# A change to a kernel

A Trainium2 kernel in raw Bass. Each change is traced through the code before it is run; then its result is given, and at the end why.

## The inputs

From the reference program:

~~~python
kernel_name = 'mk_dlrm_tower_d1_rec_r8_39d510'
~~~

The reference program's inputs, by name, type and shape:

~~~text
r_dense_features: float32 [512, 128]
ids: int32 [512, 26]
tbl_0: float32 [1250, 128]
tbl_1: float32 [1000, 128]
tbl_2: float32 [1000, 128]
tbl_3: float32 [125000, 128]
tbl_4: float32 [1250, 128]
tbl_5: float32 [12500, 128]
tbl_6: float32 [1250, 128]
tbl_7: float32 [12500, 128]
tbl_8: float32 [1250, 128]
tbl_9: float32 [1250, 128]
tbl_10: float32 [1250, 128]
tbl_11: float32 [1250, 128]
tbl_12: float32 [1000, 128]
tbl_13: float32 [1000, 128]
tbl_14: float32 [1000, 128]
tbl_15: float32 [12500, 128]
tbl_16: float32 [1250, 128]
tbl_17: float32 [1250, 128]
tbl_18: float32 [1000, 128]
tbl_19: float32 [1000, 128]
tbl_20: float32 [1250, 128]
tbl_21: float32 [12500, 128]
tbl_22: float32 [12500, 128]
tbl_23: float32 [12500, 128]
tbl_24: float32 [1000, 128]
tbl_25: float32 [1000, 128]
W_top1: float32 [607, 512]
b_top1: float32 [512]
W_top2: float32 [512, 256]
b_top2: float32 [256]
W_top3: float32 [256, 1]
~~~

## The kernel

This version passes the check below.

~~~python
from contextlib import ExitStack
import concourse.bass as bass
from concourse import mybir
F32 = mybir.dt.float32
F32R = mybir.dt.float32r
I32 = mybir.dt.int32
U32 = mybir.dt.uint32
ALU = mybir.AluOpType
ACT = mybir.ActivationFunctionType
def bass_dlrm_tower(nc, ids, dense, tables, small_ids, small_tables, w1_pairs, w1_dense, w2, params, out):
    P = 128
    B, D = dense.shape
    NT = len(tables)
    NL = len(small_tables)
    F = NT + NL + 1
    TILES = B // P
    SLOT = 32
    NS = P // SLOT
    NQ = P // NS
    HALF = (F - 1) // 2
    KP = w1_pairs.shape[0]
    NKP = w1_pairs.shape[1]
    H1 = w1_pairs.shape[2]
    H2 = w2.shape[2]
    J1, J2 = H1 // P, H2 // P
    GF = 4
    groups = [list(range(a, min(a + GF, NT))) for a in range(0, NT, GF)]
    NG = len(groups)
    QC = 8
    NCH = NQ // QC
    QB = 4
    KR = 125
    LK = [tbl.shape[0] // KR for tbl in small_tables]
    LKMAX = max(LK)
    RAW, OH = 3, 8
    WARM = 14
    assert LK[0] - 1 <= OH
    assert all(k * KR == tbl.shape[0] for k, tbl in zip(LK, small_tables))
    def onehots_before(i):
        return sum(k - 1 for k in LK[:i])
    with ExitStack() as ctx:
        def sb(name, shape, dt=F32):
            return ctx.enter_context(nc.sbuf_tensor(name, shape, dt))
        def psum(name, shape):
            return ctx.enter_context(nc.psum_tensor(name, shape, F32))
        def sem(name):
            return ctx.enter_context(nc.semaphore(name))
        ids_sb = sb("ids_sb", [P, TILES, NT], I32)
        x_sb = sb("x_sb", [P, TILES, D])
        rows = sb("rows", [P, 2, NT, D])
        small_ids_sb = sb("small_ids_sb", [P, RAW, B], I32)
        table_sb = sb("table_sb", [P, RAW, LKMAX, D])
        table_hi = sb("table_hi", [P, 2, LKMAX, D], F32R)
        table_lo = sb("table_lo", [P, 2, LKMAX, D], F32R)
        onehot = sb("onehot", [P, OH, B], F32R)
        distance = sb("distance", [P, B])
        onehot_act = sb("onehot_act", [P, 2, B], F32R)
        neg_row_no = sb("neg_row_no", [P, len(set(LK)), LKMAX])
        one = sb("one", [P, 1])
        row_no_i = sb("row_no_i", [P, len(set(LK)), LKMAX], I32)
        row_no = sb("row_no", [P, len(set(LK)), LKMAX])
        ident = sb("ident", [P, P])
        featT = sb("featT", [P, TILES, NQ, NS, SLOT])
        xT = sb("xT", [P, TILES, P])
        gram = sb("gram", [P, 2, NQ, F])
        gramT = sb("gramT", [P, 2, F + HALF, SLOT])
        pairs = sb("pairs", [P, 2, F, HALF])
        pairsT = sb("pairsT", [P, 2, NKP, P])
        w1p_sb = sb("w1p_sb", [P, NKP, H1])
        w1d_sb = sb("w1d_sb", [P, 2, H1])
        w1x = sb("w1x", [P, H1])
        w2_sb = sb("w2_sb", [P, J1, H2])
        par_sb = sb("par_sb", [P, J1 + J2 + J2])
        h1T = sb("h1T", [P, 2, J1, P])
        h2T = sb("h2T", [P, 2, J2, P])
        y_sb = sb("y_sb", [1, P, TILES])
        tr_ps = psum("tr_ps", [P, 2, GF, P])
        gram_ps = psum("gram_ps", [P, 2, 2, 512])
        mlp_ps = psum("mlp_ps", [P, 2, 512])
        ids_in, x_in, w1p_in, w1d_in, w2_in, par_in = map(sem, (
            "ids_in", "x_in", "w1p_in", "w1d_in", "w2_in", "par_in"))
        rows_in = [[sem(f"rows_in_{t}_{g}") for g in range(NG)] for t in range(TILES)]
        ident_zero, ident_ready, pad_zero = sem("ident_zero"), sem("ident_ready"), sem("pad_zero")
        w1x_ready = sem("w1x_ready")
        table_in = [sem(f"table_in_{i}") for i in range(NL)]
        small_ids_in = [sem(f"small_ids_in_{i}") for i in range(NL)]
        iota_done, row_no_ready = sem("iota_done"), sem("row_no_ready")
        hi_ready, lo_ready, onehot_made = sem("hi_ready"), sem("lo_ready"), sem("onehot_made")
        one_ready, distance_made, act_onehot_made = sem("one_ready"), sem("distance_made"), sem("act_onehot_made")
        onehot_used, lookup_stored = sem("onehot_used"), sem("lookup_stored")
        tr_done = sem("tr_done")
        tr_stored = sem("tr_stored")
        gram_done = sem("gram_done")
        diag_act, diag_dve = sem("diag_act"), sem("diag_dve")
        gramT_ready, pairs_ready = sem("gramT_ready"), sem("pairs_ready")
        pairsT_done, pairsT_ready = sem("pairsT_done"), sem("pairsT_ready")
        h1_done, h1_ready = sem("h1_done"), sem("h1_ready")
        h2_done, h2_ready = sem("h2_done"), sem("h2_ready")
        y_done, y_ready, y_out = sem("y_done"), sem("y_ready"), sem("y_out")
        LAST = TILES - 1
        def h1_block(t, j):
            if t == LAST:
                return (tr_ps[:, 0, 0, :], tr_ps[:, 1, 0, :], gram_ps[:, 0, 0, 0:P], gram_ps[:, 0, 1, 0:P])[j]
            return mlp_ps[:, j % 2, (j // 2) * P:(j // 2 + 1) * P]
        def pairs_block(t, c):
            if t == LAST:
                return (mlp_ps[0:KP, 1, 0:P], gram_ps[0:KP, 1, 0, 0:P], gram_ps[0:KP, 1, 1, 0:P])[c]
            return mlp_ps[0:KP, 1, c * P:(c + 1) * P]
        def turn(t, g):
            return 1 + t * NG + g
        slot_ends = {LAST - 2: (NG - 2, NG - 2, NG, NG), LAST - 1: (1, NG - 2, NG - 1, NG)}
        def turns_in(t, slot):
            ends = (0,) + slot_ends.get(t, (NG, NG, NG, NG))
            return [g for g in range(ends[slot], ends[slot + 1]) if t < LAST and turn(t + 1, g) > NL]
        block = ctx.enter_context(nc.Block())
        @block.sync
        def _(sp):
            def small_table(i):
                if i >= RAW:
                    sp.wait_ge(lo_ready, i - RAW + 1)
                    sp.wait_ge(onehot_made, onehots_before(i - RAW + 1))
                    sp.wait_ge(act_onehot_made, i - RAW + 1)
                every = bass.AP(small_ids.tensor, small_ids[i:i + 1, :].offset, [[0, P], [1, B]])
                sp.dma_start(small_ids_sb[:, i % RAW, :], every).then_inc(small_ids_in[i], 16)
                src = small_tables[i].rearrange("(p k) d -> p k d", p=KR)
                for part in (slice(0, KR // 16 * 16), slice(KR // 16 * 16, KR)):
                    sp.dma_start(table_sb[part, i % RAW, 0:LK[i], :], src[part]).then_inc(table_in[i], 16)
            sp.dma_start(ids_sb[:, :, :], ids.rearrange("(p t) f -> p t f", t=TILES)).then_inc(ids_in, 16)
            small_table(0)
            small_table(1)
            sp.dma_start(x_sb[:, :, :], dense.rearrange("(p t) d -> p t d", t=TILES)).then_inc(x_in, 16)
            for i in range(2, NL):
                small_table(i)
            sp.dma_start(par_sb[:, :], params).then_inc(par_in, 16)
            sp.dma_start(w1d_sb[:, :, :], w1_dense).then_inc(w1d_in, 16)
            sp.dma_start(w1p_sb[0:KP, :, :], w1_pairs).then_inc(w1p_in, 16)
            sp.dma_start(w2_sb[:, :, :], w2).then_inc(w2_in, 16)
            sp.wait_ge(y_ready, TILES)
            sp.dma_start(out.rearrange("(a p t) o -> a p (t o)", a=1, t=TILES), y_sb[:, :, :]).then_inc(y_out, 16)
            sp.wait_ge(y_out, 16)
        @block.gpsimd
        def _(pool):
            nc.gpsimd.memset(ident[:, :], 0.0).then_inc(ident_zero, 1)
            pool.wait_ge(ident_zero, 1)
            nc.gpsimd.affine_select(out=ident[:, :], in_=ident[:, :], compare_op=ALU.not_equal, fill=1.0,
                                    base=0, pattern=[[-1, P]], channel_multiplier=1).then_inc(ident_ready, 1)
            for m, n in enumerate(sorted(set(LK))):
                last = nc.gpsimd.iota(row_no_i[:, m, :], pattern=[[1, LKMAX]], base=0, channel_multiplier=n)
            last.then_inc(iota_done, 1)
            pool.wait_ge(ids_in, 16)
            for t in range(TILES):
                for g, fs in enumerate(groups):
                    if t >= 2:
                        pool.wait_ge(tr_done, turn(t - 2, g) + 1)
                    for f in fs:
                        pool.indirect_dma_start(
                            out=rows[:, t % 2, f, :], out_offset=None, in_=tables[f][:, :],
                            in_offset=bass.IndirectOffsetOnAxis(ap=ids_sb[:, t, f:f + 1].bitcast(U32), axis=0),
                        ).then_inc(rows_in[t][g], 16)
        def store_features(copy, t, g, n):
            fs = groups[g]
            src = tr_ps[:, n % 2, 0:len(fs), :].rearrange("d f (s q) -> d f s q", s=NS)
            dst = featT[:, t, :, :, 1 + fs[0]:2 + fs[-1]].rearrange("d q s f -> d f s q")
            return copy(dst, src)
        def store_diagonal(copy, t, c, s):
            src = gram_ps[SLOT * s:SLOT * (s + 1), (t * NCH + c) % 2, :, 0:QB * NS * F]
            src = src.rearrange("p b (q r g) -> p b q r g", q=QB, r=NS)[:, :, :, s, :]
            dst = gram[SLOT * s:SLOT * (s + 1), t % 2, c * QC:(c + 1) * QC, :]
            return copy(dst.rearrange("p (b q) g -> p b q g", q=QB), src)
        @block.scalar
        def _(act):
            def features(t, g):
                n = turn(t, g)
                act.wait_ge(tr_done, n + 1)
                store_features(nc.scalar.copy, t, g, n).then_inc(tr_stored, 1)
            def diagonals(t, c):
                act.wait_ge(gram_done, t * NCH + c + 1)
                if c == 0 and t >= 2:
                    act.wait_ge(gramT_ready, 2 * (t - 1))
                for s in (0, 1):
                    last = store_diagonal(nc.scalar.copy, t, c, s)
                last.then_inc(diag_act, 1)
            def hidden1(t):
                if t >= 2:
                    act.wait_ge(h2_done, J2 * (t - 1))
                for j in range(J1):
                    act.wait_ge(h1_done, t * J1 + j + 1)
                    nc.scalar.activation(h1T[:, t % 2, j, :], h1_block(t, j), ACT.Relu,
                                         bias=par_sb[:, j:j + 1]).then_inc(h1_ready, 1)
            def hidden2(t):
                if t >= 2:
                    act.wait_ge(y_done, t - 1)
                for j in range(J2):
                    act.wait_ge(h2_done, t * J2 + j + 1)
                    nc.scalar.activation(h2T[:, t % 2, j, :], mlp_ps[:, j, 0:P], ACT.Relu,
                                         bias=par_sb[:, J1 + j:J1 + j + 1]).then_inc(h2_ready, 1)
            def result(t):
                act.wait_ge(y_done, t + 1)
                nc.scalar.copy(y_sb[0:1, :, t], mlp_ps[0:1, 0, 0:P]).then_inc(y_ready, 1)
            def high_part(i):
                act.wait_ge(table_in[i], 32)
                if i >= 2:
                    act.wait_ge(onehot_used, onehots_before(i - 1))
                half = LK[i] // 2
                for ks in (slice(0, half), slice(half, LK[i])):
                    nc.scalar.copy(table_hi[0:KR, i % 2, ks, :],
                                   table_sb[0:KR, i % RAW, ks, :]).then_inc(hi_ready, 1)
            def last_onehot(i):
                act.wait_ge(small_ids_in[i], 16)
                k, kind = LK[i] - 1, sorted(set(LK)).index(LK[i])
                if i == 0:
                    act.wait_ge(row_no_ready, 2)
                    act.wait_ge(one_ready, 1)
                else:
                    act.wait_ge(act_onehot_made, i)
                nc.scalar.activation(distance[0:KR, :], small_ids_sb[0:KR, i % RAW, :], ACT.Abs,
                                     bias=neg_row_no[0:KR, kind, k:k + 1]).then_inc(distance_made, 1)
                act.wait_ge(distance_made, i + 1)
                nc.scalar.activation(onehot_act[0:KR, i % 2, :], distance[0:KR, :], ACT.Relu, scale=-1.0,
                                     bias=one[0:KR, :]).then_inc(act_onehot_made, 1)
            def store_lookup(i):
                act.wait_ge(onehot_used, onehots_before(i + 1))
                dst = featT[:, :, :, :, 1 + NT + i].rearrange("d t q s -> d t s q")
                src = gram_ps[:, i % 2, 0, :].rearrange("d (t s q) -> d t s q", t=TILES, s=NS)
                nc.scalar.copy(dst, src).then_inc(lookup_stored, 1)
            high_part(0)
            last_onehot(0)
            for i in range(NL):
                if i + 1 < NL:
                    high_part(i + 1)
                    last_onehot(i + 1)
                store_lookup(i)
                if i == 0:
                    act.wait_ge(tr_done, 1)
                    nc.scalar.copy(featT[:, :, :, :, 0].rearrange("d t q s -> d t s q"),
                                   tr_ps[:, 0, :, :].rearrange("d t (s q) -> d t s q", s=NS))
                    nc.scalar.copy(xT[:, :, :], tr_ps[:, 0, :, :]).then_inc(tr_stored, 1)
                if i > 0:
                    features((i - 1) // NG, (i - 1) % NG)
            features((NL - 1) // NG, (NL - 1) % NG)
            for g in range(NG):
                if turn(0, g) > NL:
                    features(0, g)
            act.wait_ge(par_in, 16)
            for t in range(TILES):
                for c in range(NCH - 1):
                    diagonals(t, c)
                if 1 <= t < LAST:
                    hidden1(t - 1)
                for g in turns_in(t, 0):
                    features(t + 1, g)
                diagonals(t, NCH - 1)
                for g in turns_in(t, 1):
                    features(t + 1, g)
                if t >= 1:
                    hidden2(t - 1)
                for g in turns_in(t, 2):
                    features(t + 1, g)
                if t >= 1:
                    result(t - 1)
                for g in turns_in(t, 3):
                    features(t + 1, g)
                if t == LAST - 1:
                    hidden1(t)
            hidden1(LAST)
            hidden2(LAST)
            result(LAST)
        @block.vector
        def _(dve):
            def diagonals(t, c):
                dve.wait_ge(gram_done, t * NCH + c + 1)
                for s in (2, 3):
                    last = store_diagonal(nc.vector.tensor_copy, t, c, s)
                last.then_inc(diag_dve, 1)
            def arrange_pairs(t):
                dve.wait_ge(diag_dve, NCH * (t + 1))
                dve.wait_ge(diag_act, NCH * (t + 1))
                src = gram[:, t % 2, :, :].rearrange("p q g -> p g q")
                nc.vector.transpose(gramT[:, t % 2, 0:F, :], src).then_inc(gramT_ready, 1)
                dve.wait_ge(gramT_ready, 2 * t + 1)
                if t >= 2:
                    dve.wait_ge(pairsT_done, NKP * (t - 1))
                flat = gramT[:, t % 2, :, :].rearrange("p g f -> p (g f)")
                FC = F // NKP
                for c in range(NKP):
                    if c > 0:
                        dve.wait_ge(gramT_ready, 2 * t + 2)
                    diag = bass.AP(flat.tensor, flat.offset + SLOT + c * FC * (SLOT + 1),
                                   [list(flat.ap[0]), [SLOT + 1, FC], [SLOT, HALF]])
                    nc.vector.tensor_copy(pairs[:, t % 2, c * FC:(c + 1) * FC, :], diag).then_inc(pairs_ready, 1)
                    if c == 0:
                        nc.vector.transpose(gramT[:, t % 2, F:F + HALF, :], src[:, 0:HALF, :]).then_inc(gramT_ready, 1)
            def pairs_turned(t):
                if t >= 2:
                    dve.wait_ge(h1_done, J1 * (t - 1))
                for c in range(NKP):
                    dve.wait_ge(pairsT_done, NKP * t + (c + 1 if t == LAST else NKP))
                    nc.vector.tensor_copy(pairsT[0:KP, t % 2, c, :], pairs_block(t, c)).then_inc(pairsT_ready, 1)
            def low_part(i):
                dve.wait_ge(hi_ready, 2 * (i + 1))
                if i >= 2:
                    dve.wait_ge(onehot_used, onehots_before(i - 1))
                nc.vector.tensor_tensor(table_lo[0:KR, i % 2, 0:LK[i], :], table_sb[0:KR, i % RAW, 0:LK[i], :],
                                        table_hi[0:KR, i % 2, 0:LK[i], :].bitcast(F32),
                                        ALU.subtract).then_inc(lo_ready, 1)
            def onehots(i):
                dve.wait_ge(small_ids_in[i], 16)
                kind = sorted(set(LK)).index(LK[i])
                for k in range(LK[i] - 1):
                    n = onehots_before(i) + k
                    if n >= OH:
                        dve.wait_ge(onehot_used, n - OH + 1)
                    nc.vector.tensor_scalar(onehot[0:KR, n % OH, :], small_ids_sb[0:KR, i % RAW, :],
                                            row_no[0:KR, kind, k:k + 1], None,
                                            ALU.is_equal).then_inc(onehot_made, 1)
            nc.vector.memset(one[:, :], 1.0).then_inc(one_ready, 1)
            nc.vector.memset(featT[:, :, :, :, F:SLOT], 0.0).then_inc(pad_zero, 1)
            dve.wait_ge(iota_done, 1)
            nc.vector.tensor_copy(row_no[:, :, :], row_no_i[:, :, :]).then_inc(row_no_ready, 1)
            nc.vector.tensor_scalar(neg_row_no[:, :, :], row_no_i[:, :, :], -1.0, None,
                                    ALU.mult).then_inc(row_no_ready, 1)
            dve.wait_ge(row_no_ready, 1)
            onehots(0)
            low_part(0)
            for i in range(1, NL):
                low_part(i)
                onehots(i)
            dve.wait_ge(w1d_in, 16)
            nc.vector.tensor_tensor(w1x[:, :], w1d_sb[:, 0, :], w1d_sb[:, 1, :], ALU.add).then_inc(w1x_ready, 1)
            for t in range(TILES):
                for c in range(NCH):
                    diagonals(t, c)
                    if 1 <= t < LAST and c == 1:
                        pairs_turned(t - 1)
                arrange_pairs(t)
                if t >= LAST - 1:
                    pairs_turned(t)
        @block.tensor
        def _(pe):
            def turn_features(t, g):
                n = turn(t, g)
                pe.wait_ge(rows_in[t][g], 16 * len(groups[g]))
                if n >= 2:
                    pe.wait_ge(tr_stored, n - 1)
                for i, f in enumerate(groups[g]):
                    last = nc.tensor.transpose(tr_ps[:, n % 2, i, :], rows[:, t % 2, f, :], ident[:, :])
                last.then_inc(tr_done, 1)
            def gram_chunk(t, c):
                m = t * NCH + c
                if m >= 2:
                    pe.wait_ge(diag_act, m - 1)
                    pe.wait_ge(diag_dve, m - 1)
                for i in range(QC):
                    q = c * QC + i
                    four = featT[:, t, q, :, :]
                    dst = gram_ps[:, m % 2, i // QB, (i % QB) * NS * F:(i % QB + 1) * NS * F]
                    last = nc.tensor.matmul(dst.rearrange("p (s f) -> p s f", s=NS),
                                            four.rearrange("d s f -> d (s f)"), four[:, :, 0:F],
                                            start=True, stop=True)
                last.then_inc(gram_done, 1)
            def turn_pairs(t):
                if t >= 1:
                    pe.wait_ge(h2_ready, J2 * t)
                flat = pairs[:, t % 2, :, :].rearrange("p f k -> p (f k)")
                for c in range(NKP):
                    pe.wait_ge(pairs_ready, NKP * t + c + 1)
                    nc.tensor.transpose(pairs_block(t, c), flat[:, c * KP:(c + 1) * KP],
                                        ident[:, :]).then_inc(pairsT_done, 1)
            def layer1_dense(t, j):
                nc.tensor.matmul(h1_block(t, j), w1x[:, j * P:(j + 1) * P], xT[:, t, :], start=True, stop=False)
            def layer1_pairs(t, j, c):
                last = nc.tensor.matmul(h1_block(t, j), w1p_sb[0:KP, c, j * P:(j + 1) * P],
                                        pairsT[0:KP, t % 2, c, :], start=False, stop=(c == NKP - 1))
                if c == NKP - 1:
                    last.then_inc(h1_done, 1)
            def layer1(t):
                pe.wait_ge(pairsT_ready, NKP * (t + 1))
                if t >= 1:
                    pe.wait_ge(y_ready, t)
                for j in range(J1):
                    if j >= 2:
                        pe.wait_ge(h1_ready, t * J1 + j - 1)
                    layer1_dense(t, j)
                    for c in range(NKP):
                        layer1_pairs(t, j, c)
            def layer1_last(t):
                for c in range(NKP):
                    pe.wait_ge(pairsT_ready, NKP * t + c + 1)
                    for j in range(J1):
                        layer1_pairs(t, j, c)
            def layer2_product(t, j, c):
                last = nc.tensor.matmul(mlp_ps[:, j, 0:P], w2_sb[:, c, j * P:(j + 1) * P],
                                        h1T[:, t % 2, c, :], start=(c == 0), stop=(c == J1 - 1))
                if c == J1 - 1:
                    last.then_inc(h2_done, 1)
            def layer2(t):
                for j in range(J2):
                    pe.wait_ge(h1_ready, t * J1 + J1 - 1 + j)
                    for c in range(J1):
                        if j == 0 and c == J1 - 1:
                            pe.wait_ge(h1_ready, (t + 1) * J1)
                        layer2_product(t, j, c)
            def layer2_last(t):
                pe.wait_ge(y_ready, t)
                for c in range(J1):
                    pe.wait_ge(h1_ready, t * J1 + c + 1)
                    for j in range(J2):
                        layer2_product(t, j, c)
            def layer3(t):
                for c in range(J2):
                    pe.wait_ge(h2_ready, t * J2 + c + 1)
                    last = nc.tensor.matmul(mlp_ps[0:1, 0, 0:P], par_sb[:, J1 + J2 + c:J1 + J2 + c + 1],
                                            h2T[:, t % 2, c, :], start=(c == 0), stop=(c == J2 - 1))
                last.then_inc(y_done, 1)
            def lookup(i):
                if i >= 2:
                    pe.wait_ge(lookup_stored, i - 1)
                pe.wait_ge(hi_ready, 2 * i + 1 if i == 0 else 2 * (i + 1))
                bank = gram_ps[:, i % 2, 0, :]
                last_k = LK[i] - 1
                def product(part, k, rows_of_k, start=False, stop=False):
                    return nc.tensor.matmul(bank, part[0:KR, i % 2, k, :], rows_of_k[0:KR], start=start, stop=stop)
                def made_by_dve(k):
                    n = onehots_before(i) + k
                    pe.wait_ge(onehot_made, n + 1)
                    return onehot[:, n % OH, :]
                def made_by_act():
                    pe.wait_ge(act_onehot_made, i + 1)
                    return onehot_act[:, i % 2, :]
                if i == 0:
                    for k in range(last_k):
                        if k == LK[0] // 2:
                            pe.wait_ge(hi_ready, 2)
                        product(table_hi, k, made_by_dve(k), start=(k == 0))
                    product(table_hi, last_k, made_by_act())
                    pe.wait_ge(lo_ready, 1)
                    product(table_lo, last_k, made_by_act())
                else:
                    product(table_hi, last_k, made_by_act(), start=True)
                    pe.wait_ge(lo_ready, i + 1)
                    product(table_lo, last_k, made_by_act())
                for k in range(last_k):
                    if i > 0:
                        product(table_hi, k, made_by_dve(k))
                    product(table_lo, k, made_by_dve(k), stop=(k == last_k - 1)).then_inc(onehot_used, 1)
            pe.wait_ge(ident_ready, 1)
            for i in range(WARM):
                nc.tensor.matmul(gram_ps[:, 1, 1, 0:P], ident[:, :], ident[:, :], start=True, stop=True)
            for i in range(NL):
                lookup(i)
                if i == 0:
                    pe.wait_ge(x_in, 16)
                    for t in range(TILES):
                        last = nc.tensor.transpose(tr_ps[:, 0, t, :], x_sb[:, t, :], ident[:, :])
                    last.then_inc(tr_done, 1)
                if i > 0:
                    turn_features((i - 1) // NG, (i - 1) % NG)
            turn_features((NL - 1) // NG, (NL - 1) % NG)
            for g in range(NG):
                if turn(0, g) > NL:
                    turn_features(0, g)
            pe.wait_ge(pad_zero, 1)
            pe.wait_ge(lookup_stored, NL)
            pe.wait_ge(w1x_ready, 1)
            pe.wait_ge(w1p_in, 16)
            pe.wait_ge(w2_in, 16)
            pe.wait_ge(par_in, 16)
            for t in range(TILES):
                pe.wait_ge(tr_stored, turn(t, NG - 1) + 1)
                gram_chunk(t, 0)
                gram_chunk(t, 1)
                if 1 <= t < LAST:
                    turn_pairs(t - 1)
                for c in range(2, NCH - 1):
                    gram_chunk(t, c)
                if 1 <= t < LAST:
                    layer1(t - 1)
                for g in turns_in(t, 0):
                    turn_features(t + 1, g)
                gram_chunk(t, NCH - 1)
                for g in turns_in(t, 1):
                    turn_features(t + 1, g)
                if t >= 1:
                    layer2(t - 1)
                for g in turns_in(t, 2):
                    turn_features(t + 1, g)
                if t == LAST:
                    pe.wait_ge(diag_act, NCH * TILES - 1)
                    pe.wait_ge(diag_dve, NCH * TILES - 1)
                    for j in range(J1):
                        layer1_dense(LAST, j)
                    turn_pairs(LAST)
                if t >= 1:
                    layer3(t - 1)
                if t == LAST - 1:
                    turn_pairs(t)
                for g in turns_in(t, 3):
                    turn_features(t + 1, g)
                if t == LAST - 1:
                    layer1(t)
            layer1_last(LAST)
            layer2_last(LAST)
            layer3(LAST)
def kernel(**inputs):
    import numpy as np
    import concourse.bacc as bacc
    from concourse.bass_utils import run_bass_kernel_spmd
    P = 128
    NT = 26
    SMALL = 8
    F = NT + 1
    HALF = (F - 1) // 2
    D = inputs["r_dense_features"].shape[1]
    w1 = np.asarray(inputs["W_top1"])
    H1 = w1.shape[1]
    H2 = inputs["W_top2"].shape[1]
    by_size = sorted(range(NT), key=lambda f: inputs[f"tbl_{f}"].shape[0])
    small, large = sorted(by_size[:SMALL]), sorted(by_size[SMALL:])
    slots = [0] + [1 + f for f in large + small]
    place = np.zeros((F, F), np.int64)
    iu, ju = np.triu_indices(F, k=1)
    place[iu, ju] = place[ju, iu] = D + np.arange(len(iu))
    order = np.array([place[slots[f], slots[(f + k) % F]] for f in range(F) for k in range(1, HALF + 1)])
    KP = F * HALF // 3
    w1_pairs = w1[order].reshape(3, KP, H1).transpose(1, 0, 2)
    w1_dense = np.stack([w1[0:D], w1[D + len(iu):]], axis=1)
    w2 = np.asarray(inputs["W_top2"]).reshape(-1, P, H2).transpose(1, 0, 2)
    params = np.concatenate([np.asarray(inputs[k]).reshape(-1, P).T for k in ("b_top1", "b_top2", "W_top3")], axis=1)
    ids = np.asarray(inputs["ids"])
    B = ids.shape[0]
    small_ids = ids[:, small].reshape(P, B // P, SMALL).transpose(2, 1, 0).reshape(SMALL, B)
    data = {"ids": ids[:, large], "small_ids": small_ids, "dense": inputs["r_dense_features"], "w1_pairs": w1_pairs,
            "w1_dense": w1_dense, "w2": w2, "params": params}
    data.update({f"tbl_{i}": inputs[f"tbl_{i}"] for i in range(NT)})
    nc = bacc.Bacc("TRN2", target_bir_lowering=False, num_devices=1)
    arrays, aps = {}, {}
    for name, a in data.items():
        a = np.ascontiguousarray(a)
        arrays[f"in_{name}"] = a
        aps[name] = nc.dram_tensor(f"in_{name}", a.shape, mybir.dt.from_np(a.dtype), kind="ExternalInput").ap()
    out = nc.dram_tensor("out_y", (B, 1), F32, kind="ExternalOutput").ap()
    bass_dlrm_tower(nc, aps["ids"], aps["dense"], [aps[f"tbl_{i}"] for i in large],
                    aps["small_ids"], [aps[f"tbl_{i}"] for i in small], aps["w1_pairs"], aps["w1_dense"], aps["w2"], aps["params"], out)
    r = run_bass_kernel_spmd(nc, [arrays], core_ids=[0])
    return r.results[0]["out_y"]
~~~

## The check

Each version is built for the chip and then run in the instruction-level simulator with its race detector on. The run must end, and the outputs must be finite and agree with the reference within bounds. A version can fail by a data race, a semaphore race, a deadlock, NaN or inf, wrong values, a read of memory that it has not written, or a refusal by the build. The simulator fills memory that was never written with NaN and refuses most reads of bytes that still belong to an earlier tile. The race detector takes semaphore waits and drains, with what follows from them, as order. Queue order serves between TensorE's matmuls and transposes, except in the row-tile case below; on another engine it does not order a compute instruction's write after an earlier compute instruction's read, whatever the distance. It also counts as data races, when nothing orders them, two engines on one PSUM bank and 32-partition quadrant, reads included; two matmuls from different row tiles of one tiling mode into one bank and quadrant; and two Pool instructions in which different Q7 cores both read or both write the same 16 partitions, the cores being counted from each operand's start partition. A wait on an engine's compute instruction covers its earlier compute instructions. Most reads of SBUF or PSUM bytes last written under another tensor's name are refused, padding included.

## Change 1, to the kernel above

~~~diff
--- before.py
+++ after.py
@@ -62,7 +62,6 @@
         ident = sb("ident", [P, P])
         featT = sb("featT", [P, TILES, NQ, NS, SLOT])
         xT = sb("xT", [P, TILES, P])
-        gram = sb("gram", [P, 2, NQ, F])
         gramT = sb("gramT", [P, 2, F + HALF, SLOT])
         pairs = sb("pairs", [P, 2, F, HALF])
         pairsT = sb("pairsT", [P, 2, NKP, P])
@@ -75,7 +74,7 @@
         h2T = sb("h2T", [P, 2, J2, P])
         y_sb = sb("y_sb", [1, P, TILES])
         tr_ps = psum("tr_ps", [P, 2, GF, P])
-        gram_ps = psum("gram_ps", [P, 2, 2, 512])
+        gram_ps = psum("gram_ps", [P, 2, NQ, SLOT])
         mlp_ps = psum("mlp_ps", [P, 2, 512])
         ids_in, x_in, w1p_in, w1d_in, w2_in, par_in = map(sem, (
             "ids_in", "x_in", "w1p_in", "w1d_in", "w2_in", "par_in"))
@@ -91,20 +90,22 @@
         tr_done = sem("tr_done")
         tr_stored = sem("tr_stored")
         gram_done = sem("gram_done")
-        diag_act, diag_dve = sem("diag_act"), sem("diag_dve")
         gramT_ready, pairs_ready = sem("gramT_ready"), sem("pairs_ready")
         pairsT_done, pairsT_ready = sem("pairsT_done"), sem("pairsT_ready")
         h1_done, h1_ready = sem("h1_done"), sem("h1_ready")
         h2_done, h2_ready = sem("h2_done"), sem("h2_ready")
         y_done, y_ready, y_out = sem("y_done"), sem("y_ready"), sem("y_out")
         LAST = TILES - 1
+        def bank(n):
+            half = slice(n % 2 * (NQ // 2), (n % 2 + 1) * (NQ // 2))
+            return gram_ps[:, n // 2, half, :].rearrange("p q f -> p (q f)")
         def h1_block(t, j):
             if t == LAST:
-                return (tr_ps[:, 0, 0, :], tr_ps[:, 1, 0, :], gram_ps[:, 0, 0, 0:P], gram_ps[:, 0, 1, 0:P])[j]
+                return (tr_ps[:, 0, 0, :], tr_ps[:, 1, 0, :], bank(0)[:, 0:P], bank(1)[:, 0:P])[j]
             return mlp_ps[:, j % 2, (j // 2) * P:(j // 2 + 1) * P]
         def pairs_block(t, c):
             if t == LAST:
-                return (mlp_ps[0:KP, 1, 0:P], gram_ps[0:KP, 1, 0, 0:P], gram_ps[0:KP, 1, 1, 0:P])[c]
+                return (mlp_ps[0:KP, 1, 0:P], bank(2)[0:KP, 0:P], bank(3)[0:KP, 0:P])[c]
             return mlp_ps[0:KP, 1, c * P:(c + 1) * P]
         def turn(t, g):
             return 1 + t * NG + g
@@ -162,24 +163,12 @@
             src = tr_ps[:, n % 2, 0:len(fs), :].rearrange("d f (s q) -> d f s q", s=NS)
             dst = featT[:, t, :, :, 1 + fs[0]:2 + fs[-1]].rearrange("d q s f -> d f s q")
             return copy(dst, src)
-        def store_diagonal(copy, t, c, s):
-            src = gram_ps[SLOT * s:SLOT * (s + 1), (t * NCH + c) % 2, :, 0:QB * NS * F]
-            src = src.rearrange("p b (q r g) -> p b q r g", q=QB, r=NS)[:, :, :, s, :]
-            dst = gram[SLOT * s:SLOT * (s + 1), t % 2, c * QC:(c + 1) * QC, :]
-            return copy(dst.rearrange("p (b q) g -> p b q g", q=QB), src)
         @block.scalar
         def _(act):
             def features(t, g):
                 n = turn(t, g)
                 act.wait_ge(tr_done, n + 1)
                 store_features(nc.scalar.copy, t, g, n).then_inc(tr_stored, 1)
-            def diagonals(t, c):
-                act.wait_ge(gram_done, t * NCH + c + 1)
-                if c == 0 and t >= 2:
-                    act.wait_ge(gramT_ready, 2 * (t - 1))
-                for s in (0, 1):
-                    last = store_diagonal(nc.scalar.copy, t, c, s)
-                last.then_inc(diag_act, 1)
             def hidden1(t):
                 if t >= 2:
                     act.wait_ge(h2_done, J2 * (t - 1))
@@ -221,7 +210,7 @@
             def store_lookup(i):
                 act.wait_ge(onehot_used, onehots_before(i + 1))
                 dst = featT[:, :, :, :, 1 + NT + i].rearrange("d t q s -> d t s q")
-                src = gram_ps[:, i % 2, 0, :].rearrange("d (t s q) -> d t s q", t=TILES, s=NS)
+                src = bank(2 * (i % 2)).rearrange("d (t s q) -> d t s q", t=TILES, s=NS)
                 nc.scalar.copy(dst, src).then_inc(lookup_stored, 1)
             high_part(0)
             last_onehot(0)
@@ -243,13 +232,10 @@
                     features(0, g)
             act.wait_ge(par_in, 16)
             for t in range(TILES):
-                for c in range(NCH - 1):
-                    diagonals(t, c)
                 if 1 <= t < LAST:
                     hidden1(t - 1)
                 for g in turns_in(t, 0):
                     features(t + 1, g)
-                diagonals(t, NCH - 1)
                 for g in turns_in(t, 1):
                     features(t + 1, g)
                 if t >= 1:
@@ -267,16 +253,10 @@
             result(LAST)
         @block.vector
         def _(dve):
-            def diagonals(t, c):
-                dve.wait_ge(gram_done, t * NCH + c + 1)
-                for s in (2, 3):
-                    last = store_diagonal(nc.vector.tensor_copy, t, c, s)
-                last.then_inc(diag_dve, 1)
             def arrange_pairs(t):
-                dve.wait_ge(diag_dve, NCH * (t + 1))
-                dve.wait_ge(diag_act, NCH * (t + 1))
-                src = gram[:, t % 2, :, :].rearrange("p q g -> p g q")
-                nc.vector.transpose(gramT[:, t % 2, 0:F, :], src).then_inc(gramT_ready, 1)
+                dve.wait_ge(gram_done, NCH * (t + 1))
+                src = gram_ps[:, t % 2, :, :].rearrange("p q g -> p g q")
+                nc.vector.transpose(gramT[:, t % 2, 0:F, :], src[:, 0:F, :]).then_inc(gramT_ready, 1)
                 dve.wait_ge(gramT_ready, 2 * t + 1)
                 if t >= 2:
                     dve.wait_ge(pairsT_done, NKP * (t - 1))
@@ -314,7 +294,7 @@
                                             row_no[0:KR, kind, k:k + 1], None,
                                             ALU.is_equal).then_inc(onehot_made, 1)
             nc.vector.memset(one[:, :], 1.0).then_inc(one_ready, 1)
-            nc.vector.memset(featT[:, :, :, :, F:SLOT], 0.0).then_inc(pad_zero, 1)
+            nc.vector.memset(gram_ps[:, :, NQ // 2:NQ, :], 0.0).then_inc(pad_zero, 1)
             dve.wait_ge(iota_done, 1)
             nc.vector.tensor_copy(row_no[:, :, :], row_no_i[:, :, :]).then_inc(row_no_ready, 1)
             nc.vector.tensor_scalar(neg_row_no[:, :, :], row_no_i[:, :, :], -1.0, None,
@@ -328,10 +308,8 @@
             dve.wait_ge(w1d_in, 16)
             nc.vector.tensor_tensor(w1x[:, :], w1d_sb[:, 0, :], w1d_sb[:, 1, :], ALU.add).then_inc(w1x_ready, 1)
             for t in range(TILES):
-                for c in range(NCH):
-                    diagonals(t, c)
-                    if 1 <= t < LAST and c == 1:
-                        pairs_turned(t - 1)
+                if 1 <= t < LAST:
+                    pairs_turned(t - 1)
                 arrange_pairs(t)
                 if t >= LAST - 1:
                     pairs_turned(t)
@@ -346,17 +324,14 @@
                     last = nc.tensor.transpose(tr_ps[:, n % 2, i, :], rows[:, t % 2, f, :], ident[:, :])
                 last.then_inc(tr_done, 1)
             def gram_chunk(t, c):
-                m = t * NCH + c
-                if m >= 2:
-                    pe.wait_ge(diag_act, m - 1)
-                    pe.wait_ge(diag_dve, m - 1)
+                if t >= 2 and c == 0:
+                    pe.wait_ge(gramT_ready, 2 * (t - 1))
                 for i in range(QC):
                     q = c * QC + i
-                    four = featT[:, t, q, :, :]
-                    dst = gram_ps[:, m % 2, i // QB, (i % QB) * NS * F:(i % QB + 1) * NS * F]
-                    last = nc.tensor.matmul(dst.rearrange("p (s f) -> p s f", s=NS),
-                                            four.rearrange("d s f -> d (s f)"), four[:, :, 0:F],
-                                            start=True, stop=True)
+                    for j in range(NS):
+                        one_sample = featT[:, t, q, j, 0:F]
+                        last = nc.tensor.matmul(gram_ps[SLOT * j:SLOT * j + F, t % 2, q, 0:F], one_sample, one_sample,
+                                                start=True, stop=True)
                 last.then_inc(gram_done, 1)
             def turn_pairs(t):
                 if t >= 1:
@@ -416,10 +391,10 @@
                 if i >= 2:
                     pe.wait_ge(lookup_stored, i - 1)
                 pe.wait_ge(hi_ready, 2 * i + 1 if i == 0 else 2 * (i + 1))
-                bank = gram_ps[:, i % 2, 0, :]
+                out = bank(2 * (i % 2))
                 last_k = LK[i] - 1
                 def product(part, k, rows_of_k, start=False, stop=False):
-                    return nc.tensor.matmul(bank, part[0:KR, i % 2, k, :], rows_of_k[0:KR], start=start, stop=stop)
+                    return nc.tensor.matmul(out, part[0:KR, i % 2, k, :], rows_of_k[0:KR], start=start, stop=stop)
                 def made_by_dve(k):
                     n = onehots_before(i) + k
                     pe.wait_ge(onehot_made, n + 1)
@@ -445,7 +420,7 @@
                     product(table_lo, k, made_by_dve(k), stop=(k == last_k - 1)).then_inc(onehot_used, 1)
             pe.wait_ge(ident_ready, 1)
             for i in range(WARM):
-                nc.tensor.matmul(gram_ps[:, 1, 1, 0:P], ident[:, :], ident[:, :], start=True, stop=True)
+                nc.tensor.matmul(mlp_ps[:, 1, 0:P], ident[:, :], ident[:, :], start=True, stop=True)
             for i in range(NL):
                 lookup(i)
                 if i == 0:
@@ -485,8 +460,7 @@
                 for g in turns_in(t, 2):
                     turn_features(t + 1, g)
                 if t == LAST:
-                    pe.wait_ge(diag_act, NCH * TILES - 1)
-                    pe.wait_ge(diag_dve, NCH * TILES - 1)
+                    pe.wait_ge(gramT_ready, 2 * LAST)
                     for j in range(J1):
                         layer1_dense(LAST, j)
                     turn_pairs(LAST)
~~~

### Trace

1. The diff, hunk by hunk.
   - `gram` (SBUF) goes.
   - `gram_ps` becomes `[P, 2, NQ, SLOT]`.
   - `diag_act` and `diag_dve` go. `bank(n)` is added, and `h1_block`, `pairs_block`, `store_lookup` and `lookup` use it.
   - `store_diagonal` and both `diagonals` functions go, with their calls.
   - `arrange_pairs` waits on `gram_done` and transposes straight out of PSUM.
   - The zero memset moves from the `featT` padding to `gram_ps[:, :, NQ // 2:NQ, :]`.
   - `pairs_turned(t - 1)` now opens the DVE iteration.
   - `gram_chunk` issues one matmul per sample and waits on `gramT_ready`.
   - The warm-up matmuls move to `mlp_ps[:, 1, 0:P]`.
   - The last tile waits for `gramT_ready` at `2 * LAST`.

2. Sizes. Four-entry block tables and the `(t s q)` split of 512 give TILES=4, NS=4, NQ=32, J1=4. Also NT=18, NL=8, F=27, HALF=13, NKP=3, KP=117, NG=5, NCH=4. The new `gram_ps` holds 2·32·32·4 = 8192 bytes per partition, four banks as before. With `tr_ps` (two) and `mlp_ps` (two) the total is eight. Plane 0 is banks 0 and 1, plane 1 is banks 2 and 3, and q 0..15 is the first bank of a plane. `bank(n)` merges 16×32 contiguous words into 512, one bank exactly. `out = bank(2 * (i % 2))` shadows `out` only inside `lookup`; SP still sees the outer one.

3. Is the new matmul legal and the same product? The destination is `gram_ps[SLOT * j:SLOT * j + F, t % 2, q, 0:F]`, starting at partition 0, 32, 64 or 96, with K=128 and M=27. The Trainium skill's TensorE page takes the column tile from the output's start partition at those values. All four tiles use the whole row range, so no two row tiles meet in one bank. An output of 27 words at offset 32q never crosses a bank. Each matmul is a complete `start=True, stop=True` group, so a cleared written-bit spoils no open sum. The value at partition 32j+f, column g is the old diagonal block r=s. This closes.

4. Who reads the `featT` padding whose memset is gone? The only reader was the old stationary operand `four`. The new operand is `featT[:, t, q, j, 0:F]`: slot 0 comes from the dense copy, 1..18 from `features`, 19..26 from `store_lookup`. The waits `pe.wait_ge(tr_stored, turn(t, NG - 1) + 1)` and `pe.wait_ge(lookup_stored, NL)` cover all three.

5. Does the DVE transpose read unwritten PSUM? It takes `src[:, 0:F, :]` over 128 partitions, so partitions 27..31 of each quadrant are read although no gram matmul writes them. Banks 0 and 2 were filled on all 128 partitions and 512 columns by `lookup`, since D=128. Banks 1 and 3 are filled by the memset over q 16..31 of both planes. PE waits `pad_zero` before `gram_chunk(0, 0)`, and DVE waits `gram_done`, so both fills are ordered before the read. All carry the name `gram_ps`. The stale values land in columns f=27..31 of `gramT`. The `diag` pattern has index 32 + 33f + 32k with f at most 26, hence column at most 26 and row f+1+k at most 39, inside F+HALF=40. The stale values are never selected.

6. Is the PSUM operand legal for the transpose? It is fp32, one PSUM input, 3-D `[p][27 step 1][32 step 32]`, with an SBUF output of matching shape. VectorE may read PSUM. The skill's transpose table lists the SBUF form and states no ban on a PSUM source, so a small doubt about the builder stays. The memset is a 4-byte write, which VectorE may make.

7. Bank collisions in the lookup phase. The memset touches banks 1 and 3, lookups and `store_lookup` banks 0 and 2. The warm-up formerly wrote bank 3, which would have met the memset; it now writes `mlp_ps` bank 1, which no other engine reads before `turn_pairs(0)`. This closes.

8. Collisions in the gram phase. At t=0 and 1 the planes are free after `lookup_stored` and `pad_zero`. At t=2, `gram_chunk(2, 0)` waits `gramT_ready` 2, both transposes of t=0; at t=3 it waits 4, both of t=1. Between those, DVE reads one plane while PE writes the other. Chunks 1..3 follow the same wait on PE.

9. The last tile reuses gram banks. `layer1_dense(3, j)` writes `tr_ps` and banks 0 and 1 after `gramT_ready` 6, both transposes of t=2. ACT's reads of `tr_ps` are covered by the `tr_stored` wait opening t=3. `turn_pairs(3)` writes `mlp_ps` bank 1 for c=0, then bank(2) and bank(3) for c=1, 2. Could arrange(3) still be reading plane 1? For c=1, PE waits `pairs_ready` 11. That copy follows `dve.wait_ge(gramT_ready, 2 * t + 2)`, which is 8 and covers both transposes. c=2 comes after that. `pairs_turned(3)` reads each block after its own `pairsT_done`, and the three blocks are in three banks.

10. Waits lost with `diag_dve` and `diag_act`. `arrange_pairs(2)` overwrites `gramT[:, 0]`, which DVE's own pair copies of t=0 read; the old `diag_dve` wait covered those copies. Is anything left? DVE now waits `gram_done` 12. PE issued those matmuls after `turn_pairs(0)`, which waited `pairs_ready` 3, incremented by exactly those copies. At t=3, `gram_done` 16 follows `turn_pairs(1)` and `pairs_ready` 6. The write-after-read is ordered through PE. `pairs` keeps its `pairsT_done` wait and `pairsT` its `h1_done` wait.

11. ACT without `diagonals`. `h1T` is guarded by `h2_done`, `h2T` by `y_done`, and each `mlp_ps` read by `h1_done`, `h2_done` or `y_done`. In `mlp_ps`, `layer1` waits `pairsT_ready` before overwriting bank 1 and `y_ready` before bank 0; `turn_pairs` waits `h2_ready`. None of these leaned on the removed semaphores.

12. Deadlock. DVE at t=1 opens with `pairs_turned(0)`, waiting `pairsT_done` 3. PE reaches `turn_pairs(0)` after gram chunks (1,0) and (1,1), which need only `tr_stored` 11 from ACT's t=0 features, and `pairs_ready` 3 is already given by arrange(0). PE then runs `layer1(0)`, which needs `pairsT_ready` 3 and ACT's `hidden1(0)`, first in ACT's t=1. At t=2 `pairs_turned(1)` waits `pairsT_done` 6; `turn_pairs(1)` needs `h2_ready` 2 from t=1. `arrange_pairs(2)` then needs `gram_done` 12, issued before `turn_pairs(2)`. At t=3, `gramT_ready` 6 was reached in arrange(2). `turns_in` is called in the same order on PE and ACT. No cycle appears.

13. Semaphores. `gram_done` has only PE increments, `gramT_ready` only DVE ones, and `pad_zero` one. No remaining line names a diag semaphore, `gram` or `store_diagonal`.

14. Forecast: a pass. The riskiest new access is the transpose of partitions 27..31 straight from PSUM, closed by the memset of banks 1 and 3 and the full-width lookups in banks 0 and 2. Next is the `gramT` rewrite, closed through `pe.wait_ge(pairs_ready, NKP * t + c + 1)` and `gram_done`. The residual doubt is a builder rule for the transpose's PSUM source or the column-tiled fp32 matmul.

Verdict before the run: it passes the check (chance of passing: 83 in 100).

### Result

The version passed the check. It also gave the right result on a Trainium2 chip.

## Why change 1 passed

A near version read memory that it had not written, or went out of bounds:

~~~text
RuntimeError: Attempt to read data for psum tensor gram_ps (id: 2) accessed memory that's partially uninitialized
~~~

From that version to this one:

~~~diff
--- before.py
+++ after.py
@@ -106,5 +106,5 @@
         def pairs_block(t, c):
             if t == LAST:
-                return (mlp_ps[0:KP, 1, 0:P], mlp_ps[0:KP, 1, P:2 * P], mlp_ps[0:KP, 1, 2 * P:3 * P])[c]
+                return (mlp_ps[0:KP, 1, 0:P], bank(2)[0:KP, 0:P], bank(3)[0:KP, 0:P])[c]
             return mlp_ps[0:KP, 1, c * P:(c + 1) * P]
         def turn(t, g):
@@ -295,5 +295,5 @@
                                             ALU.is_equal).then_inc(onehot_made, 1)
             nc.vector.memset(one[:, :], 1.0).then_inc(one_ready, 1)
-            nc.vector.memset(featT[:, :, :, :, F:SLOT], 0.0).then_inc(pad_zero, 1)
+            nc.vector.memset(gram_ps[:, :, NQ // 2:NQ, :], 0.0).then_inc(pad_zero, 1)
             dve.wait_ge(iota_done, 1)
             nc.vector.tensor_copy(row_no[:, :, :], row_no_i[:, :, :]).then_inc(row_no_ready, 1)
@@ -421,5 +421,5 @@
             pe.wait_ge(ident_ready, 1)
             for i in range(WARM):
-                nc.tensor.matmul(bank(3)[:, 0:P], ident[:, :], ident[:, :], start=True, stop=True)
+                nc.tensor.matmul(mlp_ps[:, 1, 0:P], ident[:, :], ident[:, :], start=True, stop=True)
             for i in range(NL):
                 lookup(i)
~~~

The tightest point is `nc.vector.transpose(gramT[:, t % 2, 0:F, :], src[:, 0:F, :])`. It reads all 128 partitions of a plane, but each new matmul writes only `SLOT * j:SLOT * j + F`, 27 of every 32. Partitions 27..31 of each quadrant need another writer under the name `gram_ps`.

In banks 0 and 2 that writer is `lookup`, through `bank(2 * (i % 2))`, 128 partitions by 512 columns. In banks 1 and 3 it is `nc.vector.memset(gram_ps[:, :, NQ // 2:NQ, :], 0.0)`, ordered by `pe.wait_ge(pad_zero, 1)` and then `gram_done`.

The near version zeroed `featT[:, :, :, :, F:SLOT]`, which no new matmul reads. Until the last tile, bank 1 was then written only by the 27-partition matmuls; its warm-up filled only `bank(3)[:, 0:P]`. The message names `gram_ps` as "partially uninitialized". Likely the read is the first transpose of `arrange_pairs(0)`, on plane 0.

The deciding rule, that a read of never-written PSUM is refused, is the check's and the message's. The padding values never reach an output: `diag` takes only columns 0..26. Moving the warm-up to `mlp_ps` keeps TensorE out of bank 3 while the memset writes there.

The trace in hindsight. The forecast was right. Step 5 decided it: it named the unwritten partitions 27..31, split the fill between `lookup` (banks 0 and 2) and the memset (banks 1 and 3), and showed that the pattern stops at column 26 and row 39. Step 4 gave the other half, that the `featT` padding no longer has a reader. Step 6 left open whether the builder takes a PSUM source for the transpose, and step 14 repeated that together with the column-tiled fp32 matmul; the build and the correct chip run settle both for these shapes. No step rested on left-out lines.

To carry over. When a full-partition VectorE transpose is moved to read PSUM directly and the matmuls write only part of each quadrant, check bank by bank which instruction first writes the remaining partitions under that tensor's name.
